# A change to a kernel

A Trainium2 kernel in Tile for eight cores. Each change is traced through the code before it is run; then its result is given, and at the end why.

## The inputs

From the reference program:

~~~python
kernel_name = 'mk_sandwich_d1_jaxref_r4_3895c6'
_drawn_inputs = setup_float32
def setup_float32(seed: int=0):
    np.random.seed(seed)
    _w = jnp.asarray
    def _L0_attn_setup():
        import jax, jax.numpy as jnp
        import numpy as np
        import math
        B, S, D = (4, 512, 256)
        H = 16
        HD = D // H
        DL = 64
        LAMBDA_DECAY = 0.01
        key = jax.random.key(0)
        ks = jax.random.split(key, 8)
        sc = lambda fan_in: 1.0 / math.sqrt(fan_in)
        return {'x': jax.random.normal(ks[0], (B, S, D), dtype=jnp.float32), 'W_q': jax.random.normal(ks[1], (D, D), dtype=jnp.float32) * sc(D), 'W_k': jax.random.normal(ks[2], (D, D), dtype=jnp.float32) * sc(D), 'W_v': jax.random.normal(ks[3], (D, D), dtype=jnp.float32) * sc(D), 'W_o': jax.random.normal(ks[4], (D, D), dtype=jnp.float32) * sc(D), 'W_down_kv': jax.random.normal(ks[5], (D, DL), dtype=jnp.float32) * sc(D), 'W_up_k': jax.random.normal(ks[6], (DL, D), dtype=jnp.float32) * sc(DL), 'W_up_v': jax.random.normal(ks[7], (DL, D), dtype=jnp.float32) * sc(DL)}
    _L0_attn_in = _L0_attn_setup()
    def _L0_ffn_setup():
        import jax, jax.numpy as jnp
        import numpy as np
        HIDDEN = 256
        N_ROUTED = 16
        N_SHARED = 2
        TOP_K = 2
        MID_R = HIDDEN // 4
        MID_S = HIDDEN // 2
        key = jax.random.key(0)
        ks = jax.random.split(key, 8)
        s = 0.02
        return {'x': jax.random.normal(ks[0], (2, 256, HIDDEN), dtype=jnp.float32), 'router_w': jax.random.normal(ks[1], (HIDDEN, N_ROUTED), dtype=jnp.float32) * s, 'wg_r': jax.random.normal(ks[2], (N_ROUTED, HIDDEN, MID_R), dtype=jnp.float32) * s, 'wu_r': jax.random.normal(ks[3], (N_ROUTED, HIDDEN, MID_R), dtype=jnp.float32) * s, 'wd_r': jax.random.normal(ks[4], (N_ROUTED, MID_R, HIDDEN), dtype=jnp.float32) * s, 'wg_s': jax.random.normal(ks[5], (N_SHARED, HIDDEN, MID_S), dtype=jnp.float32) * s, 'wu_s': jax.random.normal(ks[6], (N_SHARED, HIDDEN, MID_S), dtype=jnp.float32) * s, 'wd_s': jax.random.normal(ks[7], (N_SHARED, MID_S, HIDDEN), dtype=jnp.float32) * s}
    _L0_ffn_in = _L0_ffn_setup()
    _d = {'L0_attn_x': _L0_attn_in['x'], 'L0_attn_W_q': _L0_attn_in['W_q'], 'L0_attn_W_k': _L0_attn_in['W_k'], 'L0_attn_W_v': _L0_attn_in['W_v'], 'L0_attn_W_o': _L0_attn_in['W_o'], 'L0_attn_W_down_kv': _L0_attn_in['W_down_kv'], 'L0_attn_W_up_k': _L0_attn_in['W_up_k'], 'L0_attn_W_up_v': _L0_attn_in['W_up_v'], 'L0_ffn_router_w': _L0_ffn_in['router_w'], 'L0_ffn_wg_r': _L0_ffn_in['wg_r'], 'L0_ffn_wu_r': _L0_ffn_in['wu_r'], 'L0_ffn_wd_r': _L0_ffn_in['wd_r'], 'L0_ffn_wg_s': _L0_ffn_in['wg_s'], 'L0_ffn_wu_s': _L0_ffn_in['wu_s'], 'L0_ffn_wd_s': _L0_ffn_in['wd_s']}
    _x0 = _d['L0_attn_x']
    _d['L0_attn_x'] = jax.random.normal(jax.random.fold_in(jax.random.key(0), 1), (2, 2048, 256), dtype=_x0.dtype)
    del _x0
    return _d
def setup_float32(seed=0):
    import zlib
    import numpy as np
    out = dict(_drawn_inputs(seed))
    spreads = {}
    factors = {}
    for name, (base, spread) in spreads.items():
        noise = np.random.default_rng([zlib.crc32(name.encode()), seed]).standard_normal(out[name].shape)
        drawn = base * np.exp(spread * noise) if base else spread * noise
        out[name] = jnp.asarray(drawn.astype(out[name].dtype))
    for name, factor in factors.items():
        out[name] = (out[name] * factor).astype(out[name].dtype)
    return out
def setup_inputs():
    return {k: jnp.asarray(v).astype(jnp.bfloat16) for k, v in setup_float32(0).items()}
~~~

## The kernel

This version passes the check below. Lines that stand in the diff are not repeated here, as marked.

~~~python
# ... lines 1 to 4 stand in the diff
F32 = mybir.dt.float32
BF = mybir.dt.bfloat16
U32 = mybir.dt.uint32
ALU = mybir.AluOpType
ACTF = mybir.ActivationFunctionType
# ... lines 10 to 16 stand in the diff
    t = np.zeros((4, 128, 12), np.float32)
    dead = (0.0, -200.0)
    for c in range(4):
        for p in range(128):
            before = p % 32 < 16
            lq = math.log(1.0 / 16.0)
            pairs = [
                (-LAM, lq) if before else (LAM, -LAM * 511 + lq),
                (LAM, 0.0) if before else dead,
                dead if before else (-LAM, LAM * 511),
            ]
            for r in (1, 2, 3):
                if c + r < 4:
                    pairs.append(dead if before else (-LAM, -LAM * (512 * r - 511)))
                else:
                    pairs.append((LAM, -LAM * 512 * (4 - r)) if before else dead)
            t[c, p] = np.array(pairs, np.float32).ravel()
# ... lines 34 to 46 stand in the diff
    for m in range(8):
# ... lines 48 to 59 stand in the diff
        xs = [W([128, 4, 256], BF, f"x{r}") for r in range(4)]
        pid = nc.sync.partition_id()
        def load_x(r):
            nc.sync.dma_start(
                out=xs[r][:],
                in_=x[0, bass.ds(((pid + r) % 4) * 512, 512), :].rearrange("(a p) d -> p a d", p=128),
            )
        wk = W([128, 2, 256], BF, "wk")
        wv = W([128, 2, 256], BF, "wv")
        wq = W([128, 2, 256], BF, "wq")
        wd = W([128, 2, 64], BF, "wd")
# ... lines 71 to 102 stand in the diff
                    out=dst[:, k, 0:1024].rearrange("p (e m) -> p e m", m=64),
                    in_=ins[r_][:, k * 128 : (k + 1) * 128, :].rearrange("e p m -> p e m"),
                )
                nc.sync.dma_start(
# ... lines 107 to 152 stand in the diff
            return ap.rearrange("p (h d) -> p h d", d=16).unsqueeze(2).to_broadcast([p, n, 2, 16])
        def stats(blocks, n, name):
            st = sb.tile([128, n, 6], F32, name=name + "st", tag=f"st{n}")
            mv = sb.tile([128, n, 2], F32, name=name + "mv", tag=f"mv{n}", bufs=4)
            for i in range(n):
                nc.vector.bn_stats(st[:, i, :], blocks[i])
                nc.vector.bn_aggr(mv[:, i, :], st[:, i, :])
            ve = sb.tile([128, n], F32, name=name + "ve", tag=f"ve{n}")
            nc.vector.tensor_scalar(ve[:], mv[:, :, 1], EPS, None, op0=ALU.add)
            rs = sb.tile([128, n], F32, name=name + "rs", tag=f"rs{n}", bufs=4)
# ... lines 163 to 191 stand in the diff
                )
            if r == 0:
                nc.vector.tensor_tensor(kp[:, g, :], p, fac[1][:], op=ALU.mult)
                nc.vector.tensor_tensor(km[:, g, :], p, fac[2][:], op=ALU.mult)
# ... lines 196 to 209 stand in the diff
                        p[:, (a % 2) * 256 : (a % 2) * 256 + 256],
                        lhsT=xnT[r][:, k, a * 128 : (a + 1) * 128],
                        rhs=wcv[:, k, :],
                        start=k == 0,
                        stop=k == 1,
                    )
            nc.vector.tensor_copy(
# ... lines 217 to 400 stand in the diff
                            stop=k == 1,
                        )
                th = sb.tile([128, 512], F32, name="th", tag="th")
# ... lines 404 to 508 stand in the diff
~~~

## The check

Each version is built for the chip and then run in the instruction-level simulator with its race detector on. The run must end, and the outputs must be finite and agree with the reference within bounds. A version can fail by a data race, a semaphore race, a deadlock, NaN or inf, wrong values, a read of memory that it has not written, or a refusal by the build. The simulator fills memory that was never written with NaN and refuses most reads of bytes that still belong to an earlier tile. Tile gives a tile its slot at its first write; tiles of one tag take their slots in the order in which the code first writes them, while other ready work may be reordered; a deadlock over slots is found when the kernel is built.

## Change 1, to the kernel above

~~~diff
--- before.py
+++ after.py
@@ -1,4 +1,6 @@
 import math
+from contextlib import ExitStack
+import ml_dtypes
 import numpy as np
 import concourse.bass as bass
 from concourse import mybir
@@ -10,7 +12,6 @@
 AX = mybir.AxisListType
 LAM = 0.01
 EPS = 1e-5
-PIECES = [(0, 384), (384, 128)]
 def input_shard_spec():
     return {"L0_attn_x": ("core_a", None, None)}
 def _tables():
@@ -34,13 +35,12 @@
     return t
 def kernel(tc, ins, outs):
     nc = tc.nc
-    np_bf = mybir.dt.np(BF) if hasattr(mybir.dt, "np") else None
-    import ml_dtypes
     np_bf = ml_dtypes.bfloat16
     x = ins["L0_attn_x"]
     out = outs[0]
     tab_d = nc.inline_tensor(_tables(), name="facs")
     ident_d = nc.inline_tensor(np.eye(128).astype(np_bf), name="ident_bf")
+    identf_d = nc.inline_tensor(np.eye(128).astype(np.float32), name="ident_f32")
     jj, ii = np.meshgrid(np.arange(128), np.arange(128), indexing="ij")
     dm_d = nc.inline_tensor(np.exp(-2 * LAM * np.maximum(jj - ii, 0)).astype(np.float32), name="dmat")
     sel = np.zeros((16, 8, 128), np.float32)
@@ -48,12 +48,10 @@
         sel[2 * m, m, :64] = 1
         sel[2 * m + 1, m, 64:] = 1
     sel_d = nc.inline_tensor(sel.reshape(16, 1024).astype(np_bf), name="selmat")
-    from contextlib import ExitStack
     with ExitStack() as es:
         wp = es.enter_context(tc.sbuf_pool(name="wp", bufs=1))
         sb = es.enter_context(tc.sbuf_pool(name="sb", bufs=2))
         pp = es.enter_context(tc.sbuf_pool(name="pp", bufs=6))
-        ps = es.enter_context(tc.psum_pool(name="ps", bufs=2))
         pm = es.enter_context(tc.psum_pool(name="pm", bufs=1))
         def W(shape, dt, name):
             return wp.tile(shape, dt, name=name)
@@ -71,32 +69,33 @@
         wuk = W([64, 256], BF, "wuk")
         wuv = W([64, 256], BF, "wuv")
         ident = W([128, 128], BF, "ident")
+        identf = W([128, 128], F32, "identf")
         tab = W([128, 12], F32, "tab")
-        dm = W([128, 128], F32, "dm")
+        dm = W([128, 1, 128], F32, "dm")
         load_x(0)
-        nc.scalar.dma_start(out=ident[:], in_=ident_d[:, :])
         nc.scalar.dma_start(out=wk[:], in_=ins["L0_attn_W_k"][:, :].rearrange("(k p) d -> p k d", p=128))
         nc.scalar.dma_start(out=wv[:], in_=ins["L0_attn_W_v"][:, :].rearrange("(k p) d -> p k d", p=128))
+        nc.gpsimd.dma_start(out=ident[:], in_=ident_d[:, :])
         nc.scalar.dma_start(out=wd[:], in_=ins["L0_attn_W_down_kv"][:, :].rearrange("(k p) d -> p k d", p=128))
         nc.sync.dma_start(
             out=tab[:], in_=tab_d[bass.ds(pid % 4, 1), :, :].rearrange("a p f -> p (a f)")
         )
+        nc.scalar.dma_start(out=wq[:], in_=ins["L0_attn_W_q"][:, :].rearrange("(k p) d -> p k d", p=128))
         nc.sync.dma_start(out=wuk[:], in_=ins["L0_attn_W_up_k"][:, :])
-        nc.sync.dma_start(out=wq[:], in_=ins["L0_attn_W_q"][:, :].rearrange("(k p) d -> p k d", p=128))
         nc.sync.dma_start(out=wuv[:], in_=ins["L0_attn_W_up_v"][:, :])
         load_x(1)
+        nc.sync.dma_start(out=dm[:, 0, :], in_=dm_d[:, :])
         load_x(2)
         load_x(3)
-        nc.sync.dma_start(out=dm[:], in_=dm_d[:, :])
-        wo = W([128, 4, 256], BF, "wo")
-        nc.gpsimd.memset(wo[:], 0.0)
-        wo_src = ins["L0_attn_W_o"][:, :].rearrange("(g h d) n -> h d g n", g=4, h=4)
-        for h in range(4):
-            nc.gpsimd.dma_start(out=wo[32 * h : 32 * h + 16, :, :], in_=wo_src[h])
+        wo = W([128, 2, 256], BF, "wo")
         rw = W([128, 2, 16], BF, "rw")
-        nc.sync.dma_start(out=rw[:], in_=ins["L0_ffn_router_w"][:, :].rearrange("(k p) e -> p k e", p=128))
         wg = W([128, 2, 1280], BF, "wg")
         wu = W([128, 2, 1280], BF, "wu")
+        wdn = W([128, 10, 256], BF, "wdn")
+        selt = W([16, 1024], BF, "selt")
+        nc.sync.dma_start(out=identf[:], in_=identf_d[:, :])
+        nc.sync.dma_start(out=wo[:], in_=ins["L0_attn_W_o"][:, :].rearrange("(k p) n -> p k n", p=128))
+        nc.sync.dma_start(out=rw[:], in_=ins["L0_ffn_router_w"][:, :].rearrange("(k p) e -> p k e", p=128))
         for dst, r_, s_ in ((wg, "L0_ffn_wg_r", "L0_ffn_wg_s"), (wu, "L0_ffn_wu_r", "L0_ffn_wu_s")):
             for k in range(2):
                 nc.sync.dma_start(
@@ -107,46 +106,33 @@
                     out=dst[:, k, 1024:1280].rearrange("p (e m) -> p e m", m=128),
                     in_=ins[s_][:, k * 128 : (k + 1) * 128, :].rearrange("e p m -> p e m"),
                 )
-        wdn = W([128, 10, 256], BF, "wdn")
         nc.sync.dma_start(
             out=wdn[:, 0:8, :],
             in_=ins["L0_ffn_wd_r"][:, :, :].rearrange("e m d -> (e m) d").rearrange("(t p) d -> p t d", p=128),
         )
         nc.sync.dma_start(out=wdn[:, 8:10, :], in_=ins["L0_ffn_wd_s"][:, :, :].rearrange("n p d -> p n d"))
-        selt = W([16, 1024], BF, "selt")
         nc.sync.dma_start(out=selt[:], in_=sel_d[:, :])
+        mhalf = W([128, 4], F32, "mhalf")
+        nc.vector.memset(mhalf[:], -0.5)
         io512 = W([128, 512], F32, "io512")
         nc.gpsimd.iota(io512[:], pattern=[[1, 512]], base=0, channel_multiplier=0, allow_small_or_imprecise_dtypes=True)
-        io16 = W([128, 16], F32, "io16")
-        nc.gpsimd.iota(io16[:], pattern=[[1, 16]], base=0, channel_multiplier=0, allow_small_or_imprecise_dtypes=True)
-        mhalf = W([128, 4], F32, "mhalf")
-        nc.gpsimd.memset(mhalf[:], -0.5)
+        io16 = io512[:, 0:16]
         fac = [W([128, 512], F32, f"fac{i}") for i in range(6)]
         def make_fac(i):
             nc.scalar.activation(
                 fac[i][:], io512[:], ACTF.Exp, bias=tab[:, 2 * i + 1 : 2 * i + 2], scale=tab[:, 2 * i : 2 * i + 1]
             )
         vs = W([128, 16, 16, 32], BF, "vs")
-        nc.gpsimd.memset(vs[:, 0:4, :, 16:32], 1.0)
-        nc.gpsimd.memset(vs[:, 4:16, :, 16:32], 1.0)
         qs = W([128, 4, 512], BF, "qs")
         kp = W([128, 4, 512], BF, "kp")
         km = W([128, 4, 512], BF, "km")
         ko = W([128, 4, 3, 512], BF, "ko")
-        class Banks:
-            def __init__(self, big):
-                self.big, self.t, self.i = big, None, 3
-            def get(self, dt=F32):
-                n = 512 if dt == F32 else 1024
-                if not self.big:
-                    return pm.tile([128, n], dt, name="m", tag="m")[:]
-                if dt != F32:
-                    return ps.tile([128, 3 * n], dt, name="sbf", tag="s")[:, 0:n]
-                if self.i == 3:
-                    self.t, self.i = ps.tile([128, 3, 512], F32, name="s", tag="s"), 0
-                self.i += 1
-                return self.t[:, self.i - 1, :]
-        misc, big = Banks(False), Banks(True)
+        def misc(dt=F32):
+            return pm.tile([128, 512 if dt == F32 else 1024], dt, name="m", tag="m")[:]
+        def banks(pool):
+            def get(dt=F32):
+                return pool.tile([128, 512 if dt == F32 else 1024], dt, name="w", tag="w")[:]
+            return get
         def dup(ap):
             p = ap.shape[0]
             n = ap.shape[1] // 16
@@ -163,29 +149,31 @@
             nc.gpsimd.tensor_tensor(rs[:], ve[:], mhalf[:, 0:n], op=ALU.pow)
             return mv, rs
         xnT = [None] * 4
-        def prep_x(r, bk, act):
+        def prep_x(r, bk, first):
             mv, rs = stats([xs[r][:, a, :] for a in range(4)], 4, "x")
             xn = sb.tile([128, 4, 256], BF, name="xn", tag="xn")
             for a in range(4):
-                nc.vector.tensor_scalar(
+                eng = nc.vector if first and a % 2 == 0 else nc.gpsimd
+                eng.tensor_scalar(
                     xn[:, a, :], xs[r][:, a, :], mv[:, a, 0:1], rs[:, a : a + 1], op0=ALU.subtract, op1=ALU.mult
                 )
             t = W([128, 2, 512], BF, f"xnT{r}")
-            p = bk.get(BF)
+            p = bk(BF)
             for k in range(2):
                 for a in range(4):
                     nc.tensor.transpose(
                         p[:, k * 512 + a * 128 : k * 512 + (a + 1) * 128], xn[:, a, k * 128 : (k + 1) * 128], ident[:]
                     )
-            if act:
-                nc.scalar.copy(t[:].rearrange("p k n -> p (k n)"), p)
-            else:
-                nc.vector.tensor_copy(t[:].rearrange("p k n -> p (k n)"), p)
+                if first and k == 0:
+                    nc.scalar.copy(t[:, k, :], p[:, k * 512 : (k + 1) * 512])
+                else:
+                    nc.vector.tensor_copy(t[:, k, :], p[:, k * 512 : (k + 1) * 512])
             xnT[r] = t
         wck = W([128, 2, 512], BF, "wck")
         wcv = W([128, 2, 256], BF, "wcv")
+        wqd = W([128, 2, 512], BF, "wqd")
         def prep_k(r, g, bk):
-            p = bk.get()
+            p = bk()
             for k in range(2):
                 nc.tensor.matmul(
                     p, lhsT=wck[:, k, g * 128 : (g + 1) * 128], rhs=xnT[r][:, k, :], start=k == 0, stop=k == 1
@@ -196,14 +184,14 @@
             else:
                 nc.vector.tensor_tensor(ko[:, g, r - 1, :], p, fac[2 + r][:], op=ALU.mult)
         def prep_q(g, bk):
-            p = bk.get()
+            p = bk()
             for k in range(2):
                 nc.tensor.matmul(
                     p, lhsT=wqd[:, k, g * 128 : (g + 1) * 128], rhs=xnT[0][:, k, :], start=k == 0, stop=k == 1
                 )
             nc.vector.tensor_tensor(qs[:, g, :], p, fac[0][:], op=ALU.mult)
         def prep_v(r, a2, bk):
-            p = bk.get()
+            p = bk()
             for a in (2 * a2, 2 * a2 + 1):
                 for k in range(2):
                     nc.tensor.matmul(
@@ -217,184 +205,170 @@
                 vs[:, 4 * r + 2 * a2 : 4 * r + 2 * a2 + 2, :, 0:16],
                 p.rearrange("p (a h d) -> p a h d", a=2, d=16),
             )
-        def prep_w():
+        def prep_w(bk):
             wkvT = W([128, 2, 256], BF, "wkvT")
-            p = misc.get()
+            p = bk()
             for dt_ in range(2):
                 for k in range(2):
                     o = p[:, dt_ * 256 + k * 128 : dt_ * 256 + (k + 1) * 128]
                     nc.tensor.matmul(o, lhsT=wk[:, k, dt_ * 128 : (dt_ + 1) * 128], rhs=ident[:], start=True, stop=False)
                     nc.tensor.matmul(o, lhsT=wv[:, k, dt_ * 128 : (dt_ + 1) * 128], rhs=ident[:], start=False, stop=True)
-            nc.vector.tensor_copy(wkvT[:].rearrange("p a b -> p (a b)"), p)
+            nc.scalar.copy(wkvT[:].rearrange("p a b -> p (a b)"), p)
             wcT = W([64, 256], BF, "wcT")
-            p = misc.get()
+            p = bk()
             for dt_ in range(2):
                 nc.tensor.matmul(p[0:64, 0:256], lhsT=wd[:, dt_, :], rhs=wkvT[:, dt_, :], start=dt_ == 0, stop=dt_ == 1)
-            nc.vector.tensor_copy(wcT[:], p[0:64, 0:256])
-            for k in range(2):
-                p = big.get()
+            nc.scalar.copy(wcT[:], p[0:64, 0:256])
+            for k in range(2):
+                p = bk()
                 nc.tensor.matmul(p, lhsT=wcT[:, k * 128 : (k + 1) * 128], rhs=dup(wuk[:]), start=True, stop=True)
                 nc.scalar.copy(wck[:, k, :], p)
-            p = big.get()
+            p = bk()
             for k in range(2):
                 nc.tensor.matmul(
                     p[:, k * 256 : (k + 1) * 256], lhsT=wcT[:, k * 128 : (k + 1) * 128], rhs=wuv[:], start=True, stop=True
                 )
-            nc.vector.tensor_copy(wcv[:].rearrange("p k n -> p (k n)"), p)
-        un = W([128, 4, 512], BF, "un")
-        shuf = [16] * 16 + [16] * 16
-        def attention(q0, n):
-            kpb = 512 // n if 512 % n == 0 else 1
-            seq = [(g, kb0, h) for g in range(4) for kb0 in range(0, 16, kpb) for h in range(4)]
-            tiles = [seq[i : i + 3] for i in range(0, len(seq), 3)]
-            accs = {}
-            def qk(t):
-                s = ps.tile([128, 3, 512], F32, name="s", tag="s")
-                pt = pp.tile([128, 3, 512], BF, name="p", tag="p")
-                for i, (g, kb0, h) in enumerate(t):
+            nc.scalar.copy(wcv[:].rearrange("p k n -> p (k n)"), p)
+        order = []
+        for a in range(4):
+            if a < 3:
+                order += [(a, g, r, h) for r in range(4) for g in range(4) for h in range(4)]
+            else:
+                order += [(a, g, r, h) for g in range(4) for r in range(4) for h in range(4)]
+        tiles = [order[i : i + 3] for i in range(0, len(order), 3)]
+        accs = {}
+        def qk(ps, t):
+            s = ps.tile([128, 3, 512], F32, name="s", tag="s")
+            pt = pp.tile([128, 3, 512], BF, name="p", tag="p")
+            for kk in range(4):
+                for i, (a, g, r, h) in enumerate(t):
                     rows = slice(32 * h, 32 * h + 32)
-                    for kk in range(kpb):
-                        kb, c0 = kb0 + kk, kk * n
-                        if kb >= 4:
-                            nc.tensor.matmul(
-                                s[:, i, c0 : c0 + n],
-                                lhsT=ko[rows, g, kb // 4 - 1, (kb % 4) * 128 : (kb % 4 + 1) * 128],
-                                rhs=qs[rows, g, q0 : q0 + n],
-                                start=True,
-                                stop=True,
-                            )
-                        else:
-                            lo = min(max(kb * 128 - q0, 0), n)
-                            for src, a, b in ((km, 0, lo), (kp, lo, n)):
-                                if a < b:
-                                    nc.tensor.matmul(
-                                        s[:, i, c0 + a : c0 + b],
-                                        lhsT=src[rows, g, kb * 128 : (kb + 1) * 128],
-                                        rhs=qs[rows, g, q0 + a : q0 + b],
-                                        start=True,
-                                        stop=True,
-                                    )
-                            if lo < n and kb * 128 >= q0:
-                                nc.vector.tensor_tensor(
-                                    s[:, i, c0 + lo : c0 + lo + 128], s[:, i, c0 + lo : c0 + lo + 128], dm[:], op=ALU.mult
-                                )
-                w = kpb * n
-                nc.scalar.activation(pt[:, 0 : len(t), 0:w], s[:, 0 : len(t), 0:w], ACTF.Exp)
-                return pt
-            def pv(t, pt):
-                for i, (g, kb0, h) in enumerate(t):
-                    if (kb0, h) == (0, 0):
-                        accs[g] = pm.tile([128, 512], F32, name="acc", tag="acc")
-                    for kk in range(kpb):
-                        kb = kb0 + kk
-                        nc.tensor.matmul(
-                            accs[g][32 * h : 32 * h + 32, 0:n],
-                            lhsT=vs[:, kb, 4 * g + h, :],
-                            rhs=pt[:, i, kk * n : kk * n + n],
-                            start=kb == 0,
-                            stop=kb == 15,
-                            skip_group_check=True,
-                        )
-                    if kb0 + kpb == 16 and h == 3:
-                        a = accs[g]
-                        rc = sb.tile([128, 512], F32, name="rc", tag="rc")
-                        nc.vector.stream_shuffle(rc[:, 0:n], a[:, 0:n], shuf)
-                        rr = sb.tile([128, 512], F32, name="rr", tag="rr")
-                        nc.vector.reciprocal(rr[:, 0:n], rc[:, 0:n])
-                        nc.vector.tensor_tensor(un[:, g, q0 : q0 + n], a[:, 0:n], rr[:, 0:n], op=ALU.mult)
-            pend = []
-            for t in tiles:
-                pend.append((t, qk(t)))
-                if len(pend) > 2:
-                    pv(*pend.pop(0))
-                yield
-            while pend:
-                pv(*pend.pop(0))
-            yield
-        def post(q0, n, bk, pi):
-            nb = n // 128
-            b0 = q0 // 128
-            x1 = W([128, nb, 256], F32, f"x1_{pi}")
-            x2T = W([128, 2, n], BF, f"x2T_{pi}")
-            for b in range(nb):
-                y = bk.get()[:, 0:256]
-                for g in range(4):
+                    cols = slice(kk * 128, kk * 128 + 128)
+                    if r == 0:
+                        kt = (kp if kk <= a else km)[rows, g, cols]
+                    else:
+                        kt = ko[rows, g, r - 1, cols]
                     nc.tensor.matmul(
-                        y, lhsT=un[:, g, q0 + b * 128 : q0 + (b + 1) * 128], rhs=wo[:, g, :], start=g == 0, stop=g == 3
+                        s[:, i, cols], lhsT=kt, rhs=qs[rows, g, a * 128 : (a + 1) * 128], start=True, stop=True
                     )
-                ysb = sb.tile([128, 256], F32, name="ysb", tag="ysb")
-                nc.vector.tensor_copy(ysb[:], y)
-                mv, rs = stats([ysb[:]], 1, "y")
-                t0 = sb.tile([128, 256], F32, name="t0", tag="t0")
-                nc.vector.tensor_scalar(t0[:], ysb[:], mv[:, 0, 0:1], rs[:, 0:1], op0=ALU.subtract, op1=ALU.mult)
-                nc.vector.tensor_tensor(x1[:, b, :], t0[:], xs[0][:, b0 + b, :], op=ALU.add)
-                mv2, rs2 = stats([x1[:, b, :]], 1, "z")
-                x2 = sb.tile([128, 256], BF, name="x2", tag="x2")
-                nc.vector.tensor_scalar(x2[:], x1[:, b, :], mv2[:, 0, 0:1], rs2[:, 0:1], op0=ALU.subtract, op1=ALU.mult)
-                p = bk.get(BF)
-                for k in range(2):
-                    nc.tensor.transpose(p[:, k * 128 : (k + 1) * 128], x2[:, k * 128 : (k + 1) * 128], ident[:])
-                nc.vector.tensor_copy(
-                    x2T[:, :, b * 128 : (b + 1) * 128], p[:, 0:256].rearrange("p (k n) -> p k n", k=2)
-                )
-                yield
-            lp = bk.get()
-            for b in range(nb):
-                for k in range(2):
+            own = [i for i, (a, g, r, h) in enumerate(t) if r == 0]
+            while own:
+                n = sum(1 for i in own if t[i][0] == t[own[0]][0])
+                a, i = t[own[0]][0], own[0]
+                v = s[:, i : i + n, a * 128 : (a + 1) * 128]
+                nc.vector.tensor_tensor(v, v, dm[:].to_broadcast([128, n, 128]), op=ALU.mult)
+                own = own[n:]
+            nc.scalar.activation(pt[:, 0 : len(t), :], s[:, 0 : len(t), :], ACTF.Exp)
+            return pt
+        def pv(t, pt):
+            done = []
+            for i, (a, g, r, h) in enumerate(t):
+                if a not in accs:
+                    accs[a] = pm.tile([128, 512], F32, name="acc", tag="acc")
+                for kk in range(4):
                     nc.tensor.matmul(
-                        lp[:, b * 16 : (b + 1) * 16],
-                        lhsT=x2T[:, k, b * 128 : (b + 1) * 128],
-                        rhs=rw[:, k, :],
-                        start=k == 0,
-                        stop=k == 1,
+                        accs[a][32 * h : 32 * h + 32, g * 128 : (g + 1) * 128],
+                        lhsT=vs[:, 4 * r + kk, 4 * g + h, :],
+                        rhs=pt[:, i, kk * 128 : (kk + 1) * 128],
+                        start=(g, r, kk) == (0, 0, 0),
+                        stop=(r, kk) == (3, 3),
+                        skip_group_check=True,
                     )
-            lg = W([128, nb, 16], F32, f"lg_{pi}")
-            nc.vector.tensor_copy(lg[:].rearrange("p b e -> p (b e)"), lp[:, 0 : nb * 16])
-            mx = W([128, nb], F32, f"mx_{pi}")
-            nc.vector.reduce_max(mx[:], lg[:], axis=AX.X)
-            e = W([128, nb, 16], F32, f"e_{pi}")
-            nc.vector.tensor_tensor(e[:], lg[:], mx[:].unsqueeze(2).to_broadcast([128, nb, 16]), op=ALU.subtract)
+                if (r, h) == (3, 3):
+                    if a == 3:
+                        done.append((a, [g]))
+                    elif g == 3:
+                        done.append((a, [0, 1, 2, 3]))
+            return done
+        osb = {}
+        def norm(a, gs, bk):
+            if a not in osb:
+                osb[a] = W([128, 256], BF, f"o_{a}")
+            g0, n = gs[0], len(gs)
+            u = sb.tile([128, 512], F32, name="u", tag="u")
+            nc.vector.tensor_copy(u[:, 0 : n * 128], accs[a][:, g0 * 128 : (g0 + n) * 128])
+            p = bk()
+            for i in range(n):
+                nc.tensor.transpose(p[:, i * 128 : (i + 1) * 128], u[:, i * 128 : (i + 1) * 128], identf[:])
+            v = p[:, 0 : n * 128].rearrange("p (h d) -> p h d", d=32)
+            rc = sb.tile([128, 16], F32, name="rc", tag="rc")
+            nc.vector.reciprocal(rc[:, 0 : 4 * n], v[:, :, 16])
+            nc.vector.tensor_tensor(
+                osb[a][:, g0 * 64 : (g0 + n) * 64].rearrange("p (h d) -> p h d", d=16),
+                v[:, :, 0:16],
+                rc[:, 0 : 4 * n].unsqueeze(2).to_broadcast([128, 4 * n, 16]),
+                op=ALU.mult,
+            )
+        def post(a, bk, tail):
+            def T(shape, dt, name):
+                return W(shape, dt, f"{name}_{a}")
+            p = bk(BF)
+            for k in range(2):
+                nc.tensor.transpose(p[:, k * 128 : (k + 1) * 128], osb[a][:, k * 128 : (k + 1) * 128], ident[:])
+            oT = sb.tile([128, 2, 128], BF, name="oT", tag="oT")
+            nc.vector.tensor_copy(oT[:].rearrange("p k n -> p (k n)"), p[:, 0:256])
+            yield
+            y = bk()[:, 0:256]
+            for k in range(2):
+                nc.tensor.matmul(y, lhsT=oT[:, k, :], rhs=wo[:, k, :], start=k == 0, stop=k == 1)
+            mv, rs = stats([y], 1, "y")
+            t0 = sb.tile([128, 256], F32, name="t0", tag="t0")
+            nc.vector.tensor_scalar(t0[:], y, mv[:, 0, 0:1], rs[:, 0:1], op0=ALU.subtract, op1=ALU.mult)
+            add = nc.vector if tail else nc.gpsimd
+            x1 = T([128, 256], F32, "x1")
+            add.tensor_tensor(x1[:], t0[:], xs[0][:, a, :], op=ALU.add)
+            yield
+            mv, rs = stats([x1[:]], 1, "z")
+            x2 = sb.tile([128, 256], BF, name="x2", tag="x2")
+            nc.vector.tensor_scalar(x2[:], x1[:], mv[:, 0, 0:1], rs[:, 0:1], op0=ALU.subtract, op1=ALU.mult)
+            p = bk(BF)
+            for k in range(2):
+                nc.tensor.transpose(p[:, k * 128 : (k + 1) * 128], x2[:, k * 128 : (k + 1) * 128], ident[:])
+            x2T = T([128, 2, 128], BF, "x2T")
+            nc.vector.tensor_copy(x2T[:].rearrange("p k n -> p (k n)"), p[:, 0:256])
+            yield
+            lp = bk()[:, 0:16]
+            for k in range(2):
+                nc.tensor.matmul(lp, lhsT=x2T[:, k, :], rhs=rw[:, k, :], start=k == 0, stop=k == 1)
+            mx = T([128, 1], F32, "mx")
+            nc.vector.reduce_max(mx[:], lp, axis=AX.X)
+            e = T([128, 16], F32, "e")
+            nc.vector.tensor_scalar(e[:], lp, mx[:, 0:1], None, op0=ALU.subtract)
             nc.scalar.activation(e[:], e[:], ACTF.Exp)
-            sm = W([128, nb], F32, f"sm_{pi}")
+            top = T([128, 8], F32, "top")
+            idx = T([128, 8], U32, "idx")
+            nc.vector.max_with_indices(top[:], idx[:], e[:])
+            idf = T([128, 2], F32, "idf")
+            nc.vector.tensor_copy(idf[:], idx[:, 0:2])
+            sm = T([128, 1], F32, "sm")
             nc.vector.reduce_sum(sm[:], e[:], axis=AX.X)
-            top = W([128, nb, 8], F32, f"top_{pi}")
-            idx = W([128, nb, 8], U32, f"idx_{pi}")
-            for b in range(nb):
-                nc.vector.max_with_indices(top[:, b, :], idx[:, b, :], e[:, b, :])
-            idf = W([128, nb, 2], F32, f"idf_{pi}")
-            nc.vector.tensor_copy(idf[:], idx[:, :, 0:2])
-            den = W([128, nb], F32, f"den_{pi}")
-            nc.vector.reduce_sum(den[:], top[:, :, 0:2], axis=AX.X)
+            den = T([128, 1], F32, "den")
+            nc.vector.reduce_sum(den[:], top[:, 0:2], axis=AX.X)
             nc.vector.scalar_tensor_tensor(den[:], sm[:], 1e-9, den[:], op0=ALU.mult, op1=ALU.add)
-            nc.vector.tensor_scalar(den[:], den[:], 2.0, None, op0=ALU.mult)
             nc.vector.reciprocal(den[:], den[:])
-            wt = W([128, nb, 2], F32, f"wt_{pi}")
-            nc.vector.tensor_tensor(wt[:], top[:, :, 0:2], den[:].unsqueeze(2).to_broadcast([128, nb, 2]), op=ALU.mult)
-            cb = W([128, nb, 2, 16], BF, f"cb_{pi}")
-            comb = W([128, nb, 16], BF, f"comb_{pi}")
-            for b in range(nb):
-                for j in range(2):
-                    nc.vector.tensor_scalar(
-                        cb[:, b, j, :], io16[:], idf[:, b, j : j + 1], wt[:, b, j : j + 1], op0=ALU.is_equal, op1=ALU.mult
-                    )
-            nc.vector.tensor_tensor(comb[:], cb[:, :, 0, :], cb[:, :, 1, :], op=ALU.add)
-            combT = W([16, n], BF, f"combT_{pi}")
-            p = bk.get(BF)
-            for b in range(nb):
-                nc.tensor.transpose(p[0:16, b * 128 : (b + 1) * 128], comb[:, b, :], ident[:])
-            nc.vector.tensor_copy(combT[:], p[0:16, 0:n])
-            yield
-            mpb = 512 // n if 512 % n == 0 else 1
-            hT = W([128, 10, n], BF, f"hT_{pi}")
-            m = 0
-            while m < 10:
-                cnt = min(mpb, (8 if m < 8 else 10) - m)
-                w = cnt * n
-                gp = bk.get()
+            wt = T([128, 2], F32, "wt")
+            nc.vector.tensor_scalar(wt[:], top[:, 0:2], den[:, 0:1], 0.5, op0=ALU.mult, op1=ALU.mult)
+            cb = T([128, 2, 16], BF, "cb")
+            for j in range(2):
+                nc.vector.tensor_scalar(
+                    cb[:, j, :], io16, idf[:, j : j + 1], wt[:, j : j + 1], op0=ALU.is_equal, op1=ALU.mult
+                )
+            comb = T([128, 16], BF, "comb")
+            nc.vector.tensor_tensor(comb[:], cb[:, 0, :], cb[:, 1, :], op=ALU.add)
+            yield
+            p = bk(BF)
+            nc.tensor.transpose(p[0:16, 0:128], comb[:], ident[:])
+            combT = T([16, 128], BF, "combT")
+            nc.vector.tensor_copy(combT[:], p[0:16, 0:128])
+            yield
+            hT = T([128, 10, 128], BF, "hT")
+            for m, cnt in ((8, 2), (0, 4), (4, 4)):
+                w = cnt * 128
+                gp = bk()
                 for i in range(cnt):
                     for k in range(2):
                         nc.tensor.matmul(
-                            gp[:, i * n : (i + 1) * n],
+                            gp[:, i * 128 : (i + 1) * 128],
                             lhsT=wg[:, k, (m + i) * 128 : (m + i + 1) * 128],
                             rhs=x2T[:, k, :],
                             start=k == 0,
@@ -404,105 +378,106 @@
                 nc.scalar.activation(th[:, 0:w], gp[:, 0:w], ACTF.Tanh, scale=0.5)
                 t1 = sb.tile([128, 512], BF, name="t1", tag="t1")
                 nc.vector.scalar_tensor_tensor(t1[:, 0:w], th[:, 0:w], 1.0, gp[:, 0:w], op0=ALU.add, op1=ALU.mult)
-                if m < 8:
-                    cp = bk.get()
-                    for i in range(cnt):
-                        nc.tensor.matmul(
-                            cp[:, i * n : (i + 1) * n],
-                            lhsT=selt[:, (m + i) * 128 : (m + i + 1) * 128],
-                            rhs=combT[:, :],
-                            start=True,
-                            stop=True,
-                        )
-                    t2 = sb.tile([128, 512], BF, name="t2", tag="t2")
-                    nc.vector.tensor_tensor(t2[:, 0:w], t1[:, 0:w], cp[:, 0:w], op=ALU.mult)
-                    sc = 1.0
-                else:
-                    t2, sc = t1, 0.5
-                up = bk.get()
+                yield
+                up = bk()
                 for i in range(cnt):
                     for k in range(2):
                         nc.tensor.matmul(
-                            up[:, i * n : (i + 1) * n],
+                            up[:, i * 128 : (i + 1) * 128],
                             lhsT=wu[:, k, (m + i) * 128 : (m + i + 1) * 128],
                             rhs=x2T[:, k, :],
                             start=k == 0,
                             stop=k == 1,
                         )
-                nc.vector.scalar_tensor_tensor(
-                    hT[:, m : m + cnt, :].rearrange("p a n -> p (a n)"),
-                    t2[:, 0:w],
-                    sc,
-                    up[:, 0:w],
-                    op0=ALU.mult,
-                    op1=ALU.mult,
-                )
-                m += cnt
+                hv = hT[:, m : m + cnt, :].rearrange("p a n -> p (a n)")
+                if m == 8:
+                    nc.vector.scalar_tensor_tensor(hv, t1[:, 0:w], 0.5, up[:, 0:w], op0=ALU.mult, op1=ALU.mult)
+                    yield
+                    continue
+                t2 = sb.tile([128, 512], BF, name="t2", tag="t2")
+                nc.vector.tensor_tensor(t2[:, 0:w], t1[:, 0:w], up[:, 0:w], op=ALU.mult)
                 yield
-            fin = W([128, nb, 256], BF, f"fin_{pi}")
-            for b in range(nb):
-                y = bk.get()[:, 0:256]
-                for m in range(10):
+                cp = bk()
+                for i in range(cnt):
                     nc.tensor.matmul(
-                        y, lhsT=hT[:, m, b * 128 : (b + 1) * 128], rhs=wdn[:, m, :], start=m == 0, stop=m == 9
+                        cp[:, i * 128 : (i + 1) * 128],
+                        lhsT=selt[:, (m + i) * 128 : (m + i + 1) * 128],
+                        rhs=combT[:, :],
+                        start=True,
+                        stop=True,
                     )
-                ysb = sb.tile([128, 256], F32, name="ysb", tag="ysb")
-                nc.vector.tensor_copy(ysb[:], y)
-                mv, rs = stats([ysb[:]], 1, "y")
-                t0 = sb.tile([128, 256], F32, name="t0", tag="t0")
-                nc.vector.tensor_scalar(t0[:], ysb[:], mv[:, 0, 0:1], rs[:, 0:1], op0=ALU.subtract, op1=ALU.mult)
-                nc.vector.tensor_tensor(fin[:, b, :], t0[:], x1[:, b, :], op=ALU.add)
+                nc.vector.tensor_tensor(hv, t2[:, 0:w], cp[:, 0:w], op=ALU.mult)
                 yield
-            every = W([128, 8, nb * 256], BF, f"every_{pi}")
+            y = bk()[:, 0:256]
+            for j, m in enumerate((8, 9, 0, 1, 2, 3, 4, 5, 6, 7)):
+                nc.tensor.matmul(y, lhsT=hT[:, m, :], rhs=wdn[:, m, :], start=j == 0, stop=j == 9)
+            mv, rs = stats([y], 1, "y")
+            t0 = sb.tile([128, 256], F32, name="t0", tag="t0")
+            nc.vector.tensor_scalar(t0[:], y, mv[:, 0, 0:1], rs[:, 0:1], op0=ALU.subtract, op1=ALU.mult)
+            fin = T([128, 256], BF, "fin")
+            add.tensor_tensor(fin[:], t0[:], x1[:], op=ALU.add)
+            every = T([128, 8, 256], BF, "every")
             with tc.collective(replica_groups=[list(range(8))], shared_outs=[every[:]], sems=1) as cc:
                 (recv,) = cc.sems
-                cc.remote_dma_broadcast_einops(
-                    every[:], fin[:].rearrange("p b d -> p (b d)"), remote_sem=recv, repeat="R p f -> S p R f"
-                )
+                cc.remote_dma_broadcast_einops(every[:], fin[:], remote_sem=recv, repeat="R p f -> S p R f")
                 cc.wait_inc(recv, 16, acquire=[every[:]])
             o = out[:, :, :].rearrange("z s d -> (z s) d").rearrange("(r a p) d -> p r a d", r=8, p=128)
-            for b in range(nb):
-                nc.sync.dma_start(out=o[:, :, b0 + b, :], in_=every[:, :, b * 256 : (b + 1) * 256])
-            yield
-        wqd = W([128, 2, 512], BF, "wqd")
-        nc.scalar.copy(
-            wqd[:].rearrange("p k n -> p (k n)").rearrange("p (h t d) -> p h t d", t=2, d=16),
-            dup(wq[:].rearrange("p k n -> p (k n)")),
-        )
-        for i in range(6):
-            make_fac(i)
-        prep_w()
-        prep_x(0, big, True)
-        prep_q(0, big)
-        prep_k(0, 0, big)
-        prep_v(0, 0, big)
-        prep_v(0, 1, big)
+            nc.sync.dma_start(out=o[:, :, a, :], in_=every[:])
+            yield
         bg = []
+        with tc.psum_pool(name="pw", bufs=6) as pw:
+            bk = banks(pw)
+            prep_w(bk)
+            nc.scalar.copy(
+                wqd[:].rearrange("p k n -> p (k n)").rearrange("p (h t d) -> p h t d", t=2, d=16),
+                dup(wq[:].rearrange("p k n -> p (k n)")),
+            )
+            make_fac(0)
+            make_fac(1)
+            make_fac(2)
+            prep_x(0, bk, True)
+            prep_q(0, bk)
+            prep_k(0, 0, bk)
+            prep_q(1, bk)
+            prep_k(0, 1, bk)
+            nc.gpsimd.memset(vs[:, 0:4, :, 16:32], 1.0)
+            prep_v(0, 0, bk)
+            prep_v(0, 1, bk)
+            for i in (3, 4, 5):
+                make_fac(i)
+        nc.gpsimd.memset(vs[:, 4:16, :, 16:32], 1.0)
+        bg += [(0, lambda: prep_q(2, misc)), (0, lambda: prep_k(0, 2, misc))]
+        bg += [(1, lambda: prep_x(1, misc, False)), (1, lambda: prep_q(3, misc)), (1, lambda: prep_k(0, 3, misc))]
         for r in (1, 2, 3):
-            at = (1, 4, 9)[r - 1]
-            bg.append((at, lambda r=r: prep_x(r, misc, False)))
+            at = 5 * r - 2
+            if r > 1:
+                bg.append((at - 1, lambda r=r: prep_x(r, misc, False)))
             bg.append((at, lambda r=r: prep_k(r, 0, misc)))
             bg.append((at, lambda r=r: prep_v(r, 0, misc)))
             bg.append((at, lambda r=r: prep_v(r, 1, misc)))
-        for g in (1, 2, 3):
-            at = 21 * g - 9
-            bg.append((at, lambda g=g: prep_q(g, misc)))
-            for r in range(4):
-                bg.append((at + 2 * r, lambda g=g, r=r: prep_k(r, g, misc)))
-        t = 0
-        prev = None
-        for pi, (q0, n) in enumerate(PIECES):
-            last = pi == len(PIECES) - 1
-            t_p = 0
-            for _ in attention(q0, n):
-                while bg and bg[0][0] <= t:
+            for g in (1, 2, 3):
+                bg.append((at + g, lambda r=r, g=g: prep_k(r, g, misc)))
+        gens = []
+        with tc.psum_pool(name="ps", bufs=2, reuse_waits="tile") as ps:
+            pend = []
+            def drain():
+                for a, gs in pv(*pend.pop(0)):
+                    norm(a, gs, misc)
+                    if a < 3:
+                        gens.append(post(a, misc, False))
+            for ti, t in enumerate(tiles):
+                while bg and bg[0][0] <= ti:
                     bg.pop(0)[1]()
-                t += 1
-                t_p += 1
-                if prev is not None:
-                    next(prev, None)
-            while prev is not None and next(prev, 1) is None:
+                pend.append((t, qk(ps, t)))
+                if len(pend) > 2:
+                    drain()
+                if gens and next(gens[0], 1) == 1:
+                    gens.pop(0)
+            while pend:
+                drain()
+        for gen in gens:
+            for _ in gen:
                 pass
-            prev = post(q0, n, big if last else misc, pi)
-        for _ in prev:
-            pass
+        with tc.psum_pool(name="pt", bufs=6, reuse_waits="tile") as ptail:
+            for _ in post(3, banks(ptail), True):
+                pass
~~~

### Trace

1. Diff in order.
 - Imports move to the top and `PIECES` goes; `identf` [128,128] F32 is added; the old `ps` pool goes.
 - `dm` becomes [128,1,128]; the loads are reordered; `wo` becomes [128,2,256]; `wdn` and `selt` are declared earlier; `io16` becomes a slice of `io512`.
 - `Banks` becomes `misc` (pool `pm`, tag `m`) and `banks(pool)` (tag `w`).
 - `prep_x` splits its work over Vector and GpSimd; `prep_w` takes a pool and copies on Scalar.
 - Attention uses order (a,g,r,h) with 256 entries; `qk`, `pv`, `norm` and `post` are new, with one `acc` tile per a.
 - The driver opens `pw`, then `ps`, then `pt`, and runs a new `bg` schedule. Four collectives replace two.

2. PSUM. `pm` has tags `m` and `acc`, each one 2 KiB bank: 2 banks. `pw` takes 6 × 1, `ps` 2 × 3 and `pt` 6 × 1, never open together. The peak is 8 of 8 banks, so it fits. A bf16 tile of 1024 elements is also 2 KiB.

3. SBUF growth: `every` is 4 × 4 KiB as before in total, `hT` 4 × 2.5 KiB as before, `fin` 2 KiB. `u` adds 4 KiB, `o_a` 2 KiB, `identf` 0.5 KiB; `un` (4 KiB), `rr` and the four-group `wo` leave. In sum there is no growth.

4. First writers. `wk`, `wv`, `ident` and `wd` are loaded before `prep_w` uses them, and `xs[0]` before `prep_x` does. `wqd` is written before `prep_q(0)`; facs 0 to 2 before `prep_q`/`prep_k(0,·)`; facs 3 to 5 before any r ≥ 1 work. `vs[:,0:4,:,16:32]` and `vs[:,4:16,:,16:32]` are set to 1 before the loop. `identf`, `wo` and `selt` are loaded ahead of `norm` and `post`. `mhalf` is set before `stats`. None is missing.

5. Is every k, q and v traced before `qk` reads it? Entry e lies in tile e//3. Group g=2 starts at entry 8, tile 2; its prep is at 0. Group g=3 is entry 12, tile 4; prep at 1. r=1 starts at entry 16, tile 5; `at`=3, with g=1,2,3 at 4,5,6 against tiles 6,8,9. r=2: `at`=8 against tile 10, g=3 at 11 against 14. r=3: `at`=13 against tile 16, g=3 at 16 against entry 60, tile 20. `prep_x(1)` is at 1, `prep_x(2)` at 7, `prep_x(3)` at 12, each before its users. The list is ascending, so `bg[0][0] <= ti` blocks nothing. All are early enough.

6. Decay choice. The old code used `km` for queries below the key block and `kp` from it on, with `dm` on the diagonal. The new one takes `kp if kk <= a else km` and multiplies columns a*128 by `dm`. For a=1: kk=0 `kp`, kk=1 `kp` with `dm`, kk=2,3 `km`. Same mathematics. The `own` runs: tile 5 holds entries 15 (r=0), 16, 17 (r=1), so own=[0]; tile 21 holds entry 63 (a=0, r=3) and 64, 65 (a=1, r=0), so own=[1,2], n=2; for a=3 each r=0 run is four contiguous entries. The slices are right.

7. Row tiles in one bank? Matmuls of entry i use rows 32h and write bank i only, so each bank sees one row tile per `s` tile, even with kk outermost. The PSUM page of the Trainium skill makes different row tiles in one bank a collision; here concurrent row tiles go to different banks. The previous user of a slot was read by Exp before release.

8. Accumulation bits. `start=(g, r, kk) == (0, 0, 0)` fires once per h, hence once per quadrant of the `acc` bank. For a<3 the first four entries are g=0, r=0, h=0..3; columns of g=1 then find clear bits and overwrite, and r=1 adds. For a=3, g=0 runs over all r, then g=1 starts on clear columns. No later start clears a partial sum, and the skill's PSUM page gives exactly this idiom for disjoint columns. `vs` is 32 wide, so all 32 rows of each quadrant are written and `u` holds no NaN.

9. Does `accs[1]` take the single `acc` slot before `accs[0]` is read? In `pv` of tile 21 entry 63 ends a=0, entry 64 writes `accs[1]`, and `norm(0)` is traced only after `pv` returns. A release depends on all accessors, the copy into `u` included, so the first matmul of `accs[1]` waits for that copy. The copy depends only on matmuls of a=0, plus a slot of `u`, and is on Vector; it needs nothing from TensorE after entry 63. The transposes of `norm` read `u`, not the accumulator. The graph has no cycle, and the copy may go ahead of the stalled matmul. Tile 42 (entries 126, 127, then 128) is alike; 192 is divisible by 3, so a=3 starts on its own tile. Nothing reads stale bytes.

10. For a=3 and g of 0 or 1, `norm(3,[g])` reads columns of g in a bank where g+1 is accumulating. Same-bank accesses of two engines in one tile are serialised, and a synchronised read in mid-group is allowed by the skill.

11. Is tag `m` held across a yield with another user between? In `post`, each of `p`, `y`, `lp`, `gp`, `up` and `cp` has its last reader before the next `yield` or `bk()`. `th`/`t1` are read by the `up` step; `t1` and `t2` cross yields, but generators run one at a time through `gens[0]`, so the two buffers suffice. No slot cycle.

12. Layout. Transposing `u` gives [query, 32h+d]; column 16 of each 32 is the sum of ones, the denominator. `osb` gets head 4g+h at column 16(4g+h), which is the row order of `wo` under `(k p) n -> p k n`. fp32 transposes use an fp32 identity and fp32 PSUM.

13. Router and experts. Old: top/(2·den). New: top·(1/den)·0.5, the same. Routed: t1·up·cp, with the half inside wt; shared: 0.5. `hT` is summed over all ten m. Output `o[:, :, a, :]` is [128,8,256], matching `every`.

14. Engine legality. GpSimd gets `tensor_scalar` on `xn`, the adds for x1 and fin, and memset: all SBUF. PSUM reads by `bn_stats`, `reduce_max` and `tensor_scalar` are on Vector with one PSUM input; in `norm` the `rc` operand is SBUF. The `qk` product takes `s` from PSUM and `dm` from SBUF.

15. Pool reuse: `ps` and `pt` take banks of closed pools with `reuse_waits="tile"`. Its implementation is not printed; by its name it waits per tile, and no line shows a missing wait. Collectives use separate `every_a` tiles, each acquired before its output DMA, in the same order on all cores.

16. Weighed: no step leads to a fault. The riskiest new access is the first write of `accs[1]` before `norm(0)` in trace order, closed by the release's dependence on `nc.vector.tensor_copy(u[:, 0 : n * 128], ...)`. The residual doubt is bank reuse between pools. The forecast is a pass.

Verdict before the run: it passes the check (chance of passing: 80 in 100).

### Result

The version passed the check.

## Why change 1 passed

A near version read memory that it had not written, or went out of bounds:

~~~text
concourse.bass_interp.WorkerFailure: Worker process crashed during simulation: 1 (exit code 1), 2 (exit code 1), 3 (exit code 1), 4 (exit code 1), 5 (exit code 1), 6 (exit code 1), 7 (exit code 1), 8 (exit code 1)
Worker 1 raised RuntimeError: Attempt to read data for sbuf tensor fac2_161 (id: 30) accessed memory that's uninitialized
(The other workers' errors are in this exception's `raised`, and on stderr.)
~~~

From that version to this one:

~~~diff
--- before.py
+++ after.py
@@ -435,8 +435,8 @@
             make_fac(0)
             make_fac(1)
+            make_fac(2)
             prep_x(0, bk, True)
             prep_q(0, bk)
             prep_k(0, 0, bk)
-            make_fac(2)
             prep_q(1, bk)
             prep_k(0, 1, bk)
~~~

The easiest place to break is the prologue. The old driver ran `for i in range(6): make_fac(i)` before any `prep_k`; this change splits those calls and places them among the preparation work. `prep_k(0, 0, bk)` multiplies by `fac[1][:]` into `kp` and by `fac[2][:]` into `km`, so both tables must be written earlier in the code. `make_fac(2)` stands ahead of `prep_x(0, bk, True)` and satisfies this.

The near version had `make_fac(2)` after `prep_k(0, 0, bk)`. The tile pages say Tile tracks RAW, WAR and WAW from tile access history. A read traced before the only write therefore has no producer to wait for; at most the later write waits for the read. All eight workers crashed; the one error printed, that of worker 1, names `fac2_161` as uninitialized. The reading instruction is not named; it is likely the `km` product in `prep_k(0, 0, bk)`, the only use of `fac[2]` before the late write.

The later tables hold by the same rule: `fac[3]` to `fac[5]` are read only by `prep_k` with r of 1 or more, first queued at tile 3, while `for i in (3, 4, 5)` runs before the attention loop. Likewise `make_fac(0)` precedes `prep_q(0, bk)`, which reads `fac[0]`.

The trace in hindsight. The forecast was right. Step 4 decided it: "facs 0 to 2 before `prep_q`/`prep_k(0,·)`" is exactly the order that the near version lacked, though the step did not quote the `km` line that reads `fac[2]`. One detail of step 11 is false: `th` is not read by the `up` step. Its only reader is the `scalar_tensor_tensor` that writes `t1`, before the `yield`, so of these three only `t1` and `t2` cross yields, and the step's conclusion stands. The pass settles, for the simulator, the doubt of step 9 about `accs[1]` being written in the code before `norm(0)` reads `accs[0]`. It also settles the bank reuse of step 15, which rested on a guess from the name `reuse_waits="tile"`. Neither is settled for the chip, which was not run.

To carry over. When a block of table-building calls is split and moved among its consumers, match each table index to its first read in code order, since a read traced before the write gets no wait on it.
